# Residual path of the second layer: early store to the output, accumulating output DMA, and a smaller pool for the x tiles

A Trainium2 kernel in Tile, reviewed for correctness before it was run.

## The reference

~~~python
import numpy as np
import jax
import jax.numpy as jnp
def _softmax(x, axis=-1):
    return jax.nn.softmax(x, axis=axis)
def _gelu(x):
    return jax.nn.gelu(x, approximate=True)
def _silu(x):
    return jax.nn.silu(x)
def _sigmoid(x):
    return jax.nn.sigmoid(x)
def _layernorm(x, axis=-1, eps=1e-5):
    m = jnp.mean(x, axis=axis, keepdims=True)
    v = jnp.var(x, axis=axis, keepdims=True)
    return (x - m) / jnp.sqrt(v + eps)
def _scatter_add(tgt, idx, src, axis=0):
    return tgt.at[idx].add(src)
def _segment_sum(src, seg, n):
    return jax.ops.segment_sum(src, seg, n)
kernel_name = 'mk_adj_preln_d2_adj_512_15693a'
def setup_inputs(seed: int = 0):
    np.random.seed(seed)
    _w = jnp.asarray
    def _rec_inputs():
        import jax
        import jax.numpy as jnp
        _gk = jax.random.key(seed)
        x = 7.22e-05 + 1 * jax.random.normal(jax.random.fold_in(_gk, 1), (128, 128, 512), jnp.float32)
        _w = (1.0 + jnp.arange(128, dtype=jnp.float32)) ** -0.5
        _w = _w / _w.mean()
        _pij = jnp.clip(0.125 * _w[:, None] * _w[None, :], 0.0, 1.0)
        _a = jax.random.uniform(jax.random.fold_in(_gk, 2), (128, 128)) < _pij
        _af = _a.astype(jnp.float32)
        adj = _af
        return x, adj
    x, adj = _rec_inputs()
    def _L0_gnn_setup():
        import jax, jax.numpy as jnp
        import numpy as np
        B, N, D = (8, 2048, 512)
        key = jax.random.key(seed)
        k1, k2, k3, k4, k5 = jax.random.split(key, 5)
        neuron_states = jax.random.normal(k1, (B, N, D), dtype=jnp.float32)
        adjacency = jax.random.randint(k2, (N, N), 0, 2).astype(jnp.float32)
        scale = 1.0 / np.sqrt(D)
        Wq = jax.random.normal(k3, (D, D), dtype=jnp.float32) * scale
        Wk = jax.random.normal(k4, (D, D), dtype=jnp.float32) * scale
        Wv = jax.random.normal(k5, (D, D), dtype=jnp.float32) * scale
        return {'neuron_states': neuron_states, 'adjacency': adjacency, 'Wq': Wq, 'Wk': Wk, 'Wv': Wv}
    _L0_gnn_all = _L0_gnn_setup()
    _L0_gnn_in = {k: v for k, v in _L0_gnn_all.items() if k in ('Wq', 'Wk', 'Wv', )}
    del _L0_gnn_all
    def _L1_gnn_setup():
        import jax, jax.numpy as jnp
        import numpy as np
        B, N, D = (4, 2048, 512)
        H, HD = (8, 64)
        key = jax.random.key(seed)
        ks = jax.random.split(key, 6)
        x = jax.random.normal(ks[0], (B, N, D), dtype=jnp.float32)
        adj = (jax.random.uniform(ks[1], (N, N)) < 0.1).astype(jnp.float32)
        adj = jnp.maximum(adj, jnp.eye(N, dtype=jnp.float32))
        s = 0.02
        Wq = jax.random.normal(ks[2], (D, H * HD), dtype=jnp.float32) * s
        Wk = jax.random.normal(ks[3], (D, H * HD), dtype=jnp.float32) * s
        Wv = jax.random.normal(ks[4], (D, H * HD), dtype=jnp.float32) * s
        bq = jnp.zeros((H * HD,), dtype=jnp.float32)
        bk = jnp.zeros((H * HD,), dtype=jnp.float32)
        bv = jnp.zeros((H * HD,), dtype=jnp.float32)
        return {'x': x, 'adj': adj, 'Wq': Wq, 'bq': bq, 'Wk': Wk, 'bk': bk, 'Wv': Wv, 'bv': bv}
    _L1_gnn_all = _L1_gnn_setup()
    _L1_gnn_in = {k: v for k, v in _L1_gnn_all.items() if k in ('Wq', 'bq', 'Wk', 'bk', 'Wv', 'bv', )}
    del _L1_gnn_all
    return {
        "x": x,
        "adj": adj,
        "L0_gnn_Wq": _L0_gnn_in["Wq"],
        "L0_gnn_Wk": _L0_gnn_in["Wk"],
        "L0_gnn_Wv": _L0_gnn_in["Wv"],
        "L1_gnn_Wq": _L1_gnn_in["Wq"],
        "L1_gnn_bq": _L1_gnn_in["bq"],
        "L1_gnn_Wk": _L1_gnn_in["Wk"],
        "L1_gnn_bk": _L1_gnn_in["bk"],
        "L1_gnn_Wv": _L1_gnn_in["Wv"],
        "L1_gnn_bv": _L1_gnn_in["bv"],
    }
def reference(x, adj, L0_gnn_Wq, L0_gnn_Wk, L0_gnn_Wv, L1_gnn_Wq, L1_gnn_bq, L1_gnn_Wk, L1_gnn_bk, L1_gnn_Wv, L1_gnn_bv):
    import jax
    import jax.numpy as jnp
    def _L0_gnn_ref(neuron_states, adjacency, Wq, Wk, Wv):
        import jax, jax.numpy as jnp
        import numpy as np
        B, N, D = (8, 2048, 512)
        q = jnp.einsum('bnd,ed->bne', neuron_states, Wq)
        k = jnp.einsum('bnd,ed->bne', neuron_states, Wk)
        v = jnp.einsum('bnd,ed->bne', neuron_states, Wv)
        rel = jnp.einsum('bnd,bmd->bnm', q, k)
        rel = adjacency.T[None, :, :] * rel
        rel = rel / jnp.linalg.norm(rel, axis=2, keepdims=True)
        return jnp.einsum('bnm,bmd->bnd', rel, v)
    def _L1_gnn_ref(x, adj, Wq, bq, Wk, bk, Wv, bv):
        import jax, jax.numpy as jnp
        import numpy as np
        B, N, D = (4, 2048, 512)
        H, HD = (8, 64)
        b, n, _ = x.shape
        q = (x @ Wq + bq).reshape(b, n, H, HD)
        k = (x @ Wk + bk).reshape(b, n, H, HD)
        v = (x @ Wv + bv).reshape(b, n, H, HD)
        scores = jnp.einsum('bihd,bjhd->bhij', q, k) / jnp.sqrt(jnp.float32(HD))
        mask = jnp.where(adj == 0, jnp.float32(-1000000000.0), jnp.float32(0.0))
        scores = scores + mask[None, None, :, :]
        weights = jax.nn.softmax(scores, axis=-1)
        out = jnp.einsum('bhij,bjhd->bihd', weights, v)
        return out.reshape(b, n, H * HD)
    h = jnp.maximum(_layernorm(x, axis=-1), 0.0)
    x = x + _L0_gnn_ref(h, adj, L0_gnn_Wq, L0_gnn_Wk, L0_gnn_Wv)
    h = jnp.maximum(_layernorm(x, axis=-1), 0.0)
    x = x + _L1_gnn_ref(h, adj, L1_gnn_Wq, L1_gnn_bq, L1_gnn_Wk, L1_gnn_bk, L1_gnn_Wv, L1_gnn_bv)
    return x
_drawn_inputs = setup_inputs
def setup_inputs(seed=0):
    import zlib
    import numpy as np
    out = dict(_drawn_inputs(seed))
    spreads = {'L1_gnn_bq': (0.0, 0.8), 'L1_gnn_bk': (0.0, 0.8), 'L1_gnn_bv': (0.0, 0.1)}
    factors = {'L1_gnn_Wq': 8.0, 'L1_gnn_Wk': 8.0}
    for name, (base, spread) in spreads.items():
        noise = np.random.default_rng([zlib.crc32(name.encode()), seed]).standard_normal(out[name].shape)
        drawn = base * np.exp(spread * noise) if base else spread * noise
        out[name] = jnp.asarray(drawn.astype(out[name].dtype))
    for name, factor in factors.items():
        out[name] = (out[name] * factor).astype(out[name].dtype)
    return out
~~~

## The kernel before

This version passed the check below.

~~~python
from contextlib import ExitStack
import concourse.bass as bass
import concourse.tile as tile
from concourse import mybir
from concourse.bass import ts
from concourse.masks import make_identity
from concourse._compat import with_exitstack
F32 = mybir.dt.float32
AF = mybir.ActivationFunctionType
ALU = mybir.AluOpType
AX = mybir.AxisListType
P = 128
G = 4
EPS = 1e-5
NEG = -1.0e9
@with_exitstack
def kernel_body(
    ctx: ExitStack,
    tc: tile.TileContext,
    x: bass.AP,
    adj: bass.AP,
    wq0: bass.AP,
    wk0: bass.AP,
    wv0: bass.AP,
    wq1: bass.AP,
    bq1: bass.AP,
    wk1: bass.AP,
    bk1: bass.AP,
    wv1: bass.AP,
    bv1: bass.AP,
    out: bass.AP,
):
    nc = tc.nc
    B, N, D = x.shape
    assert N == P and B % G == 0
    KD = D // P
    H, HD = 8, 64
    NH = KD
    NG = B // G
    HF = D // 2
    PSUM = bass.MemoryType.PSUM
    const = ctx.enter_context(tc.tile_pool(name="const", bufs=1))
    xpool = ctx.enter_context(tc.tile_pool(name="xpool", bufs=12))
    hpool = ctx.enter_context(tc.tile_pool(name="hpool", bufs=1))
    ppool = ctx.enter_context(tc.tile_pool(name="ppool", bufs=1))
    rpool = ctx.enter_context(tc.tile_pool(name="rpool", bufs=4))
    npool = ctx.enter_context(tc.tile_pool(name="npool", bufs=3))
    tpool = ctx.enter_context(tc.tile_pool(name="tpool", bufs=2))
    wpool = ctx.enter_context(tc.tile_pool(name="wpool", bufs=3))
    work = ctx.enter_context(tc.tile_pool(name="work", bufs=2))
    small = ctx.enter_context(tc.tile_pool(name="small", bufs=8))
    scratch = ctx.enter_context(
        tc.tile_pool(name="scratch", bufs=4, space=bass.MemoryType.DRAM)
    )
    ps_mm = ctx.enter_context(tc.tile_pool(name="ps_mm", bufs=4, space=PSUM))
    ps_s = ctx.enter_context(tc.tile_pool(name="ps_s", bufs=1, space=PSUM))
    ps_o = ctx.enter_context(tc.tile_pool(name="ps_o", bufs=2, space=PSUM))
    x_tiles = {}
    def load(g: int, b: int, queue):
        xb = xpool.tile([P, D], F32, tag="xb", name=f"xb_{g}_{b}")
        queue.dma_start(xb, x[g * G + b])
        x_tiles[g, b] = xb
    ident = const.tile([P, P], F32, tag="ident", name="ident")
    make_identity(nc, ident)
    ones = const.tile([P, 32], F32, tag="ones", name="ones")
    nc.vector.memset(ones, 1.0)
    mhalf = const.tile([P, G], F32, tag="mhalf", name="mhalf")
    nc.vector.memset(mhalf, -0.5)
    W11, W21, W22, T1, T2, T3, T4N = range(7)
    wc = {
        n: const.tile([P, 7, 2, HF], F32, tag=f"wc_{n}", name=f"wc_{n}") for n in ("a", "v0", "q", "k", "v1")
    }
    def sums(n: str, w12, eng):
        c = wc[n]
        eng.tensor_tensor(c[:, T1], w12, c[:, W11], ALU.subtract)
        eng.tensor_tensor(c[:, T2], c[:, W22], c[:, T1], ALU.subtract)
        eng.tensor_tensor(c[:, T3], c[:, W22], w12, ALU.subtract)
        eng.tensor_tensor(c[:, T4N], c[:, W21], c[:, T2], ALU.subtract)
    raw = {}
    for name, w, tag in (("q", wq0, "pq"), ("k", wk0, "pk"), ("v", wv0, "pv0")):
        raw[name] = ppool.tile([P, KD, D], F32, tag=tag, name=f"raw_{name}")
    for k in range(KD):
        for name, w, queue in (("q", wq0, nc.scalar), ("k", wk0, nc.sync)):
            queue.dma_start(raw[name][:, k, :], w[ts(k, P), :])
    for b in range(G):
        load(0, b, nc.sync)
    adj_sb = const.tile([P, P], F32, tag="adj", name="adj_sb")
    nc.sync.dma_start(adj_sb, adj)
    nc.sync.dma_start(raw["v"], wv0.rearrange("(k p) d -> p k d", p=P))
    mask = const.tile([P, P], F32, tag="mask", name="mask")
    bq_sb = const.tile([P, NH], F32, tag="bq", name="bq_sb")
    bk_sb = const.tile([P, NH], F32, tag="bk", name="bk_sb")
    bv_sb = const.tile([P, H * HD], F32, tag="bv", name="bv_sb")
    w12 = {}
    def place(n: str, m: int, ps, w12, copy):
        copy(wc[n][:, W11 if m < 2 else W21, m % 2, :], ps[:, 0:HF])
        copy(w12[:, m, :] if m < 2 else wc[n][:, W22, m % 2, :], ps[:, HF:D])
    def weights0(between):
        a12 = rpool.tile([P, 2, HF], F32, tag="r", name="a12")
        idle = ps_o.tile([P, P], F32, tag="po", name="idle")
        for _ in range(16):
            nc.tensor.transpose(idle, ident, ident)
        pa = [ps_mm.tile([P, D], F32, tag="mm", name=f"pa_{m}") for m in range(KD)]
        for k in range(KD):
            for m in range(KD):
                nc.tensor.matmul(
                    pa[m], lhsT=raw["q"][:, k, ts(m, P)], rhs=raw["k"][:, k, :],
                    start=(k == 0), stop=(k == KD - 1),
                )
            if k == KD - 2:
                between()
        for m in range(KD):
            place("a", m, pa[m], a12, nc.vector.tensor_copy)
        sums("a", a12, nc.vector)
    def weights_v0():
        v12 = rpool.tile([P, 2, HF], F32, tag="r", name="v12")
        for m in range(KD):
            pt = ps_mm.tile([P, KD, P], F32, tag="mm", name=f"pwv_{m}")
            for k in range(KD):
                nc.tensor.transpose(pt[:, k, :], raw["v"][:, k, ts(m, P)], ident)
            place("v0", m, pt.rearrange("p k e -> p (k e)"), v12, nc.scalar.copy)
        w12["v0"] = v12
        nc.vector.tensor_scalar(mask, adj_sb, 0.0, NEG, ALU.is_equal, ALU.mult)
    def load1():
        for name, w in (("q", wq1), ("k", wk1), ("v1", wv1)):
            wr = w.rearrange("(k p) d -> p k d", p=P)
            nc.gpsimd.dma_start(
                wc[name][:, W11 : W21 + 1].rearrange("p h k d -> p (h k) d"), wr[:, :, 0:HF]
            )
            nc.gpsimd.dma_start(wc[name][:, W22], wr[:, 2:4, HF:D])
            w12[name] = wpool.tile([P, 2, HF], F32, tag="wT", name=f"w12_{name}")
            nc.gpsimd.dma_start(w12[name], wr[:, 0:2, HF:D])
        nc.gpsimd.dma_start(bq_sb, bq1.rearrange("(e p) -> p e", p=P))
        nc.gpsimd.dma_start(bk_sb, bk1.rearrange("(e p) -> p e", p=P))
        nc.gpsimd.dma_start(bv_sb, bv1.partition_broadcast(P))
    class Weights1:
        def scale(self):
            SC = HD**-0.5
            nc.scalar.mul(wc["q"][:, 0:3], wc["q"][:, 0:3], SC)
            nc.scalar.mul(w12["q"], w12["q"], SC)
            nc.scalar.mul(bq_sb, bq_sb, SC)
        def sumw(self):
            sums("v0", w12["v0"], nc.gpsimd)
        def loadx(self):
            for b in range(G):
                load(2, b, nc.gpsimd)
        def sumq(self):
            sums("q", w12["q"], nc.vector)
        def sumk(self):
            sums("k", w12["k"], nc.vector)
        def sumv(self):
            sums("v1", w12["v1"], nc.gpsimd)
    EN = mybir.EngineType
    TB, BK = 4, 32
    def send_blocks(src, n: int, name: str):
        f = 8 * BK // n
        d = scratch.tile([n, P, TB, f], F32, tag=f"d{n}", name=f"d_{name}")
        nc.scalar.dma_start(d.rearrange("n p j f -> p n (j f)"), src.rearrange("p n j f -> p n (j f)"))
        return d
    def fetch_blocks(d, n: int, name: str):
        u = tpool.tile([P, n * TB, 8 * BK // n], F32, tag="u", name=f"u_{name}")
        dv = d.rearrange("n (i q) j f -> j q (n i) f", q=BK)
        for j in range(TB):
            nc.sync.dma_start(u[j * BK : (j + 1) * BK], dv[j])
        return u
    class Product:
        def __init__(self, layer, n: str, dest, turned: bool, bias=None, name: str = ""):
            self.h, self.c, self.dest, self.turned = layer, wc[n], dest, turned
            self.bias, self.name, self.ps, self.r = bias, name, {}, {}
        def quarter(self, i, j):
            if self.turned:
                return self.dest[:, 2 * j : 2 * j + 2, i * HF : (i + 1) * HF]
            return self.dest[:, 2 * i : 2 * i + 2, j * HF : (j + 1) * HF]
        def mm(self, bank: str, w: int, xs, first: bool):
            if first:
                self.ps[bank] = ps_mm.tile([P, 2, HF], F32, tag="mm", name=f"{self.name}_{bank}")
            ps = self.ps[bank]
            for m in range(2):
                for k in range(2):
                    ws, xk = self.c[:, w, k, :], xs[:, k, :]
                    lhsT, rhs = (ws[:, ts(m, P)], xk) if self.turned else (xk[:, ts(m, P)], ws)
                    nc.tensor.matmul(
                        ps[:, m, :], lhsT=lhsT, rhs=rhs,
                        start=first and m == 0 and k == 0, stop=k == 1, skip_group_check=True,
                    )
            return ps
        def copy(self, to, ps, j):
            if self.bias is None:
                nc.scalar.copy(to, ps)
            elif self.turned:
                for m in range(2):
                    nc.scalar.activation(
                        to[:, m, :], ps[:, m, :], AF.Identity,
                        bias=self.bias[:, 2 * j + m : 2 * j + m + 1],
                    )
            else:
                row = self.bias[:, j * HF : (j + 1) * HF]
                nc.vector.tensor_tensor(to, ps, row[:, None, :].to_broadcast([P, 2, HF]), ALU.add)
        def keep(self, key: str, ps, j):
            self.r[key] = rpool.tile([P, 2, HF], F32, tag="r", name=f"{self.name}_{key}")
            self.copy(self.r[key], ps, j)
        def add(self, i, j, ps, key: str):
            nc.vector.tensor_tensor(self.quarter(i, j), ps, self.r.pop(key), ALU.add)
        def P1(self):
            self.keep("r1", self.mm("x", W11, self.h.x11, True), 0)
        def P2(self):
            self.add(0, 0, self.mm("y", W21, self.h.x12, True), "r1")
        def P5(self):
            self.keep("r5", self.mm("z", T1, self.h.s[0], True), 1)
        def P6(self):
            self.keep("r2", self.mm("x", T2, self.h.s[1], False), 1)
        def P3(self):
            self.add(0, 1, self.mm("z", W22, self.h.s[3], False), "r2")
        def P7(self):
            self.add(1, 1, self.mm("x", T3, self.h.s[2], False), "r5")
        def P4(self):
            self.copy(self.quarter(1, 0), self.mm("x", T4N, self.h.x22, False), 0)
    class Layer:
        n: int
        def __init__(self, g: int):
            n, self.g = self.n, g
            self.mv = small.tile([P, G, 2], F32, tag=f"mv{n}", bufs=2, name=f"mv{n}_{g}")
            self.rstd = small.tile([P, G], F32, tag=f"rstd{n}", bufs=2, name=f"rstd{n}_{g}")
            self.shift = small.tile([P, G], F32, tag=f"shift{n}", bufs=2, name=f"shift{n}_{g}")
            self.half, self.d, self.u = {}, {}, {}
        def load(self, b):
            if (self.g, b) not in x_tiles:
                load(self.g, b, nc.gpsimd)
        def stat(self, b):
            n, g = self.n, self.g
            st = small.tile([P, 6], F32, tag=f"st{n}", name=f"st{n}_{g}_{b}")
            nc.vector.bn_stats(st, x_tiles[g, b])
            nc.vector.bn_aggr(self.mv[:, b, :], st)
        def inv(self, i):
            two = slice(2 * i, 2 * i + 2)
            mean, rstd, shift = self.mv[:, two, 0], self.rstd[:, two], self.shift[:, two]
            nc.gpsimd.tensor_scalar(rstd, self.mv[:, two, 1], EPS, None, ALU.add)
            nc.gpsimd.tensor_tensor(rstd, rstd, mhalf[:, 0:2], ALU.pow)
            nc.gpsimd.tensor_scalar(shift, mean, -1.0, None, ALU.mult)
            nc.gpsimd.tensor_tensor(shift, shift, rstd, ALU.mult)
        def hn(self, i):
            n, g = self.n, self.g
            hn = npool.tile([P, 2, TB, KD, BK], F32, tag="e", name=f"hn{n}_{g}_{i}")
            for r in range(2):
                b = 2 * i + r
                nc.scalar.activation(
                    hn[:, r], x_tiles[g, b].rearrange("p (k j q) -> p j k q", j=TB, q=BK), AF.Relu,
                    bias=self.shift[:, b : b + 1], scale=self.rstd[:, b : b + 1],
                )
            self.d[i] = send_blocks(hn.rearrange("p n j k q -> p n j (k q)"), 2, f"h{n}_{g}_{i}")
        def rd(self, i):
            self.u[i] = fetch_blocks(self.d.pop(i), 2, f"h{self.n}_{self.g}_{i}")
        def T(self, i):
            half = self.half_tile(i)
            nc.vector.transpose(
                half.rearrange("p k (t i) -> p t k i", i=BK),
                self.u.pop(i).rearrange("p t (k q) -> p t k q", q=BK),
            )
        def hn_pe(self, i):
            hn = npool.tile([P, 2, KD, P], F32, tag="e", name=f"hn_{i}")
            for r in range(2):
                b = 2 * i + r
                nc.scalar.activation(
                    hn[:, r].rearrange("p k q -> p (k q)"), x_tiles[self.g, b], AF.Relu,
                    bias=self.shift[:, b : b + 1], scale=self.rstd[:, b : b + 1],
                )
            self.d[i] = hn
        def turn_pe(self, i):
            half, hn = self.half_tile(i), self.d.pop(i)
            for r in range(2):
                pt = ps_o.tile([P, KD, P], F32, tag="po", name=f"pt_{2 * i + r}")
                for k in range(KD):
                    nc.tensor.transpose(pt[:, k, :], hn[:, r, k, :], ident)
                nc.scalar.copy(half[:, :, ts(r, P)], pt)
        def half_tile(self, i):
            n, g = self.n, self.g
            half = hpool.tile([P, KD, HF], F32, tag=f"h{n}{i}", name=f"h{n}_{g}_{i}")
            self.half[i] = half
            if i == 0:
                self.x11, self.x12 = half[:, 0:2, :], half[:, 2:4, :]
            else:
                self.x21, self.x22 = half[:, 0:2, :], half[:, 2:4, :]
            return half
        def sumA(self):
            n, g = self.n, self.g
            self.s = {
                i: hpool.tile([P, 2, HF], F32, tag=f"s{n}{i}", name=f"s{n}_{g}_{i}")
                for i in ((0, 1, 2, 3) if n == 0 else (0, 1, 3))
            }
            if n:
                self.s[2] = self.x21
            nc.vector.tensor_tensor(self.s[0], self.x21, self.x22, ALU.add)
            nc.vector.tensor_tensor(self.s[1], self.s[0], self.x11, ALU.subtract)
        def sumB(self):
            nc.vector.tensor_tensor(self.s[3], self.x12, self.s[1], ALU.subtract)
            nc.vector.tensor_tensor(self.s[2], self.x11, self.x21, ALU.subtract)
        def turned(self, k, b):
            return self.half[b // 2][:, k, ts(b % 2, P)]
    class Layer0(Layer):
        n = 0
        def start(self):
            g = self.g
            self.gT = ppool.tile([P, KD, G * P], F32, tag="pgv", name=f"gT_{g}")
            self.v = ppool.tile([P, G, D], F32, tag="pv0", name=f"v0_{g}")
            self.po = {}
            self.G = Product(self, "a", self.gT, True, name=f"pg_{g}")
            self.V = Product(self, "v0", self.v, False, name=f"pv0_{g}")
        def R(self):
            pr = ps_o.tile([P, G, P], F32, tag="po", name=f"pr_{self.g}")
            for b in range(G):
                for k in range(KD):
                    nc.tensor.matmul(
                        pr[:, b, :], lhsT=self.turned(k, b), rhs=self.gT[:, k, ts(b, P)],
                        start=(k == 0), stop=(k == KD - 1),
                    )
            self.pr = pr
        def mask_rel(self):
            pr = self.pr
            self.rel = work.tile([P, G, P], F32, tag="rel", bufs=1, name=f"rel_{self.g}")
            nc.vector.tensor_tensor(
                self.rel, pr, adj_sb[:, None, :].to_broadcast([P, G, P]), ALU.mult
            )
        def square(self):
            self.sq = rpool.tile([P, G, P], F32, tag="r", name=f"sq_{self.g}")
            nc.scalar.activation(
                self.sq.rearrange("p c (b q) -> p b c q", q=BK),
                self.rel.rearrange("p b (c q) -> p b c q", q=BK),
                AF.Square,
            )
        def N(self):
            pn = self.V.ps["y"].rearrange("p m (b q) -> p (m b) q", q=BK)[:, 0:G, :]
            for c in range(TB):
                nc.tensor.matmul(
                    pn[c * BK : (c + 1) * BK, :, :], lhsT=ones, rhs=self.sq[:, c, :],
                    start=True, stop=True, skip_group_check=True,
                )
        def norms(self):
            self.rn = small.tile([P, G], F32, tag="rn", name=f"rn_{self.g}")
            sums = small.tile([P, G, BK], F32, tag="sums", bufs=1, name=f"sums_{self.g}")
            nc.vector.transpose(sums.rearrange("p b q -> p (b q)"), self.V.ps["y"].rearrange("p m h -> p (m h)")[:, 0:P])
            nc.gpsimd.tensor_tensor(self.rn, sums[:, :, 0], mhalf, ALU.pow)
        def O(self, b):
            po = ps_o.tile([P, D], F32, tag="po", name=f"po0_{self.g}_{b}")
            nc.tensor.matmul(po, lhsT=self.rel[:, b, :], rhs=self.v[:, b, :], start=True, stop=True)
            self.po[b] = po
        def xO(self, b):
            po = self.po.pop(b)
            xb = x_tiles[self.g, b]
            nc.vector.scalar_tensor_tensor(xb, po, self.rn[:, b : b + 1], xb, ALU.mult, ALU.add)
    class Layer1(Layer):
        n = 1
        def start(self):
            g = self.g
            self.qT = ppool.tile([P, NH, G * P], F32, tag="pq", name=f"qT_{g}")
            self.kT = ppool.tile([P, NH, G * P], F32, tag="pk", name=f"kT_{g}")
            self.Q = Product(self, "q", self.qT, True, bq_sb, name=f"pq_{g}")
            self.K = Product(self, "k", self.kT, True, bk_sb, name=f"pk_{g}")
            self.rs, self.wT, self.ps, self.nmax, self.po, self.e = {}, {}, {}, {}, {}, {}
            self.half_s = {}
            self.dw, self.uw, self.total, self.do, self.uo = {}, {}, {}, {}, {}
        def start_v(self):
            self.v = ppool.tile([P, G, D], F32, tag="pgv", name=f"v1_{self.g}")
            self.V = Product(self, "v1", self.v, False, bv_sb, name=f"pv1_{self.g}")
        def S(self, b):
            g = self.g
            if b == 1 or (b == 3 and g == NG - 1):
                half = [ps_o.tile([P, NH, P], F32, tag="po", name=f"pso_{g}_{r}") for r in range(2)]
            else:
                pss = ps_s.tile([P, 2, NH, P], F32, tag="ps", name=f"pss_{g}_{b}")
                half = [pss[:, r] for r in range(2)]
                self.ps[b] = pss.rearrange("p r k j -> p (r k) j")
            self.half_s[b] = half
            for k in range(NH):
                for r in range(2):
                    rows = slice(r * HD, (r + 1) * HD)
                    nc.tensor.matmul(
                        half[r][:, k, :],
                        lhsT=self.qT[rows, k, ts(b, P)], rhs=self.kT[rows, k, ts(b, P)],
                        start=True, stop=True,
                    )
        def mk(self, b):
            self.add_mask(b)
            self.mx(b)
        def add_mask(self, b):
            sc = self.ps[b]
            nc.vector.tensor_tensor(sc, sc, mask[:, None, :].to_broadcast([P, H, P]), ALU.add)
        def mx(self, b):
            g, sc = self.g, self.ps[b]
            self.nmax[b] = small.tile([P, H], F32, tag="nmax", bufs=2, name=f"nmax_{g}_{b}")
            nc.vector.tensor_reduce(self.nmax[b], sc, AX.X, ALU.max, negate=True)
        def ex(self, b):
            g, sc, nmax = self.g, self.ps.pop(b), self.nmax.pop(b)
            self.total[b] = small.tile([P, H], F32, tag="total", bufs=4, name=f"total_{g}_{b}")
            e = npool.tile([P, TB, H, BK], F32, tag="e", name=f"e_{g}_{b}")
            for i in range(H):
                nc.scalar.activation(
                    e[:, :, i, :], sc[:, i, :].rearrange("p (j q) -> p j q", q=BK), AF.Exp,
                    bias=nmax[:, i : i + 1], accum_out=self.total[b][:, i : i + 1],
                )
            self.dw[b] = send_blocks(e.rearrange("p j h q -> p (j h q)").rearrange(
                "p (n j f) -> p n j f", n=1, j=TB), 1, f"w_{g}_{b}")
        def wr(self, b):
            self.uw[b] = fetch_blocks(self.dw.pop(b), 1, f"w_{self.g}_{b}")
        def wt(self, b):
            g = self.g
            self.rs[b] = small.tile([P, H], F32, tag="rs", bufs=8, name=f"rs_{g}_{b}")
            nc.vector.reciprocal(self.rs[b], self.total.pop(b))
            self.wT[b] = wpool.tile([P, H, P], F32, tag="wT", name=f"wT_{g}_{b}")
            nc.vector.transpose(
                self.wT[b].rearrange("p h (t i) -> p t h i", i=BK),
                self.uw.pop(b).rearrange("p t (h q) -> p t h q", q=BK),
            )
        def ex_h(self, b, r):
            g, sc, nmax = self.g, self.half_s[b][r], self.nmax[b]
            if r == 0:
                self.total[b] = small.tile([P, H], F32, tag="total", bufs=4, name=f"total_{g}_{b}")
                self.e[b] = npool.tile([P, TB, H, BK], F32, tag="e", name=f"e_{g}_{b}")
            e = self.e[b]
            for k in range(NH):
                i = r * NH + k
                nc.scalar.activation(
                    e[:, :, i, :], sc[:, k, :].rearrange("p (j q) -> p j q", q=BK), AF.Exp,
                    bias=nmax[:, i : i + 1], accum_out=self.total[b][:, i : i + 1],
                )
            if r == 1:
                self.dw[b] = send_blocks(self.e.pop(b).rearrange("p j h q -> p (j h q)").rearrange(
                    "p (n j f) -> p n j f", n=1, j=TB), 1, f"w_{g}_{b}")
        def exC(self, b):
            self.ex_h(b, 0)
        def exD(self, b):
            self.ex_h(b, 1)
        def mk_r(self, b, r):
            sc = self.half_s[b][r]
            nc.vector.tensor_tensor(sc, sc, mask[:, None, :].to_broadcast([P, NH, P]), ALU.add)
            if r == 0:
                self.nmax[b] = small.tile([P, H], F32, tag="nmax", bufs=2, name=f"nmax_{self.g}_{b}")
            nc.vector.tensor_reduce(
                self.nmax[b][:, r * NH : (r + 1) * NH], sc, AX.X, ALU.max, negate=True
            )
        def ex_r(self, b, r):
            g, sc, nmax = self.g, self.half_s[b][r], self.nmax[b]
            if r == 0:
                self.total[b] = small.tile([P, H], F32, tag="total", bufs=4, name=f"total_{g}_{b}")
                self.e[b] = npool.tile([P, H, P], F32, tag="e", name=f"en_{g}_{b}")
            for i in range(r * NH, (r + 1) * NH):
                nc.scalar.activation(
                    self.e[b][:, i, :], sc[:, i - r * NH, :], AF.Exp,
                    bias=nmax[:, i : i + 1], accum_out=self.total[b][:, i : i + 1],
                )
        def tw(self, b):
            g = self.g
            self.wT[b] = wpool.tile([P, H, P], F32, tag="wT", name=f"wT_{g}_{b}")
            for r in range(2):
                pt = ps_mm.tile([P, NH, P], F32, tag="mm", name=f"pw_{g}_{b}_{r}")
                for k in range(NH):
                    nc.tensor.transpose(pt[:, k, :], self.e[b][:, r * NH + k, :], ident)
                nc.scalar.copy(self.wT[b][:, r * NH : (r + 1) * NH, :], pt)
            self.rs[b] = small.tile([P, H], F32, tag="rs", bufs=8, name=f"rs_{g}_{b}")
            nc.vector.reciprocal(self.rs[b], self.total.pop(b))
        def An(self, b):
            wT, self.po[b] = self.wT.pop(b), []
            parts = 2 if b == G - 1 else 1
            n = NH // parts
            for t in range(parts):
                pool, tag = (ps_mm, "mm") if b % 2 else (ps_o, "po")
                po = pool.tile([P, 2 * n * HD], F32, tag=tag, name=f"pn1_{self.g}_{b}_{t}")
                for k in range(n):
                    for r in range(2):
                        i = 2 * (t * n + k) + r
                        nc.tensor.matmul(
                            po[:, ts(2 * k + r, HD)], lhsT=wT[:, r * NH + t * n + k, :],
                            rhs=self.v[:, b, ts(i, HD)], start=True, stop=True,
                        )
                self.po[b].append(po)
        def fin(self, b):
            g, xb, rs, pos = self.g, x_tiles.pop((self.g, b)), self.rs.pop(b), self.po.pop(b)
            o = work.tile([P, D], F32, tag="o", name=f"o_{g}_{b}")
            n = NH // len(pos)
            for t, po in enumerate(pos):
                cols = slice(2 * t * n * HD, 2 * (t + 1) * n * HD)
                nc.vector.tensor_tensor(
                    o[:, cols].rearrange("p (k r d) -> p k r d", k=n, r=2),
                    po.rearrange("p (k r d) -> p k r d", k=n, r=2),
                    rs.rearrange("p (r k) -> p k r", r=2)[:, t * n : (t + 1) * n, :, None].to_broadcast(
                        [P, n, 2, HD]
                    ),
                    ALU.mult,
                )
                (nc.vector if b >= G - 2 else nc.gpsimd).tensor_tensor(
                    xb[:, cols], xb[:, cols], o[:, cols], ALU.add
                )
                (nc.scalar if b == G - 2 else nc.sync).dma_start(out[g * G + b][:, cols], xb[:, cols])
        def mkA(self, b):
            self.mk_r(b, 0)
        def mkB(self, b):
            self.mk_r(b, 1)
        def exA(self, b):
            self.ex_r(b, 0)
        def exB(self, b):
            self.ex_r(b, 1)
        def A(self, i):
            for b in range(2 * i, 2 * i + 2):
                wT = self.wT.pop(b)
                po = ps_o.tile([P, NH, P], F32, tag="po", name=f"po1_{self.g}_{b}")
                for k in range(NH):
                    for r in range(2):
                        nc.tensor.matmul(
                            po[r * HD : (r + 1) * HD, k, :],
                            lhsT=self.v[:, b, ts(2 * k + r, HD)], rhs=wT[:, r * NH + k, :],
                            start=True, stop=True,
                        )
                self.po[b] = po
        def oc(self, i):
            g = self.g
            oT = npool.tile([P, 2, TB, NH, BK], F32, tag="e", name=f"oT_{g}_{i}")
            for n in range(2):
                nc.scalar.copy(oT[:, n], self.po.pop(2 * i + n).rearrange("p k (j q) -> p j k q", q=BK))
            self.do[i] = send_blocks(oT.rearrange("p n j k q -> p n j (k q)"), 2, f"o_{g}_{i}")
        def rdo(self, i):
            self.uo[i] = fetch_blocks(self.do.pop(i), 2, f"o_{self.g}_{i}")
        def ot(self, i):
            g, u = self.g, self.uo.pop(i)
            for n in range(2):
                b = 2 * i + n
                xb = x_tiles.pop((g, b))
                o = work.tile([P, NH, TB, BK], F32, tag="o", name=f"o_{g}_{b}")
                nc.vector.transpose(
                    o.rearrange("p k t q -> p t k q"),
                    u[:, n * TB : (n + 1) * TB].rearrange("p t (k q) -> p t k q", q=BK),
                )
                heads = o.rearrange("p k t q -> p k (t q)").rearrange("p k (r d) -> p k r d", r=2)
                nc.vector.tensor_tensor(
                    heads, heads,
                    self.rs.pop(b).rearrange("p (r k) -> p k r", r=2)[:, :, :, None].to_broadcast(
                        [P, NH, 2, HD]
                    ),
                    ALU.mult,
                )
                nc.gpsimd.tensor_tensor(xb, xb, o.rearrange("p k t q -> p (k t q)"), ALU.add)
                nc.gpsimd.dma_start(out[g * G + b], xb)
    FIRST = """
        m.sumA m.sumB m.start f.stat0 f.stat1 f.inv0 m.G.P1 m.G.P2 f.stat2 f.stat3 f.inv1 w.sumw m.G.P5 f.hn0 f.rd0 m.G.P6
        w.scale m.G.P3 m.V.P1 f.hn1 f.rd1 w.sumv w.loadx m.G.P7 m.V.P2 w.sumq m.G.P4 m.V.P5
        m.R m.mask_rel m.square f.T0 m.V.P6 m.V.P3 m.N m.norms m.V.P7 m.O0 m.xO0 m.O1 m.xO1 n.stat0 n.stat1
        n.inv0 m.V.P4 n.hn0 n.rd0 f.T1 f.start f.G.P1 f.sumA m.O2 m.xO2 m.O3 m.xO3 n.stat2 n.stat3 n.inv1
        f.G.P5 f.sumB f.G.P6 n.hn1 n.rd1 f.G.P3 f.G.P7 n.T0 f.G.P2 f.G.P4 w.sumk n.T1 n.start
    """.split()
    SECOND = """
        l.Q.P1 l.sumA l.Q.P2 l.sumB l.K.P1 l.K.P2 l.Q.P5 l.Q.P6 f.load0 f.load1 l.Q.P3 l.K.P5 l.K.P6 l.Q.P7
        l.K.P3 l.K.P7 l.S0 l.mk0 f.load2 f.load3 l.Q.P4 l.K.P4 l.ex0 l.wr0 m.V.P1 f.stat0 f.stat1 f.inv0
        m.V.P2 m.V.P5 m.R m.mask_rel m.square f.stat2 f.stat3 f.inv1 m.V.P6 l.S1 m.N l.S2 l.mkA1 m.norms l.exC1
        l.mkB1 l.exD1 l.wr1 l.wt0 m.V.P3 l.add_mask2 m.V.P7 m.O0 m.xO0 m.O1 m.xO1 n.stat0 n.stat1 n.inv0
        m.V.P4 l.mx2 n.hn0 n.rd0 l.exC2 l.exD2 l.wr2 l.start_v l.V.P1 m.O2 m.xO2 m.O3 m.xO3 n.stat2 n.stat3 n.inv1
        l.V.P2 l.wt1 l.V.P5 n.hn1 n.rd1 l.V.P6
        l.V.P3 n.T0 l.V.P7 l.S3 l.A0 l.mk3 l.oc0 l.wt2 l.V.P4 l.ex3 n.T1 n.start
    """.split()
    ORDER = """
        l.Q.P1 p.rdo0 l.sumA l.Q.P2 p.wr3 m.hn0 l.sumB l.K.P1 m.rd0 l.K.P2 p.ot0 l.Q.P5 l.Q.P6 m.hn1 m.rd1
        l.Q.P3 l.Q.P7 p.wt3 m.T0 l.K.P5 l.K.P6 l.Q.P4 f.load0 f.load1 l.K.P3
        l.K.P7 m.T1 m.sumA m.sumB m.start m.G.P1 l.K.P4 m.G.P2 l.S0 p.A1 l.mk0 p.oc1 p.rdo1 m.G.P5 m.G.P6
        l.ex0 l.wr0 m.G.P3 m.V.P1 m.G.P7 p.ot1 m.V.P2 f.stat0 f.stat1 f.inv0 m.G.P4 m.V.P5
        l.wt0 f.load2 f.load3 m.R m.mask_rel m.square m.V.P6 l.S1 m.N l.S2 l.mkA1 m.norms l.exC1 l.mkB1 l.exD1
        l.wr1 m.V.P3 l.add_mask2 m.V.P7 m.O0 m.xO0 m.O1 m.xO1 n.stat0 n.stat1 n.inv0 m.V.P4 l.mx2
        n.hn0 n.rd0 l.exC2 l.exD2 l.wr2 l.start_v l.V.P1 m.O2 m.xO2 m.O3 m.xO3 n.stat2 n.stat3 n.inv1
        l.V.P2 l.wt1 l.V.P5 n.hn1 n.rd1 l.V.P6 f.stat2 f.stat3 f.inv1
        l.V.P3 n.T0 l.V.P7 l.S3 l.A0 l.mk3 l.oc0 l.wt2 l.V.P4 l.ex3 n.T1 n.start
    """.split()
    LAST = """
        l.Q.P1 p.rdo0 l.sumA l.Q.P2 p.wr3 l.sumB l.K.P1 l.K.P2 p.ot0 l.Q.P5 l.Q.P6 l.Q.P3 p.wt3 l.K.P5 l.K.P6
        p.A1 p.oc1 p.rdo1 l.K.P3 l.Q.P7 l.S0 l.mk0 l.K.P7 l.ex0 l.wr0 l.Q.P4 p.ot1 l.K.P4 l.S1 l.mkA1 l.exC1
        l.start_v l.V.P1 l.mkB1 l.exD1 l.wr1 l.V.P2 l.wt0 l.V.P5 l.S2 l.S3 l.add_mask2 l.mx2 l.exA2 l.exB2 l.V.P6
        l.mkA3 l.exA3 l.V.P3 l.V.P7 l.tw2 l.wt1 l.mkB3 l.exB3 l.V.P4 l.An0 l.fin0 l.An1 l.fin1 l.tw3 l.An2 l.fin2
        l.An3 l.fin3
    """.split()
    def run(order, **who):
        for step in order:
            name, *path = step.split(".")
            at = who.get(name)
            if at is None:
                continue
            if len(path) == 2:
                getattr(getattr(at, path[0]), path[1])()
            elif path[0][-1].isdigit():
                getattr(at, path[0][:-1])(int(path[0][-1]))
            else:
                getattr(at, path[0])()
    with tc.manual_schedule(engines={EN.PE, EN.SP, EN.Pool, EN.DVE, EN.Activation}):
        p, l, m = None, None, Layer0(0)
        for b in range(G):
            m.stat(b)
        m.inv(0)
        m.inv(1)
        for b in range(G):
            load(1, b, nc.gpsimd)
        load1()
        m.hn_pe(0)
        m.hn_pe(1)
        f = Layer0(1)
        weights0(lambda: m.turn_pe(0))
        m.turn_pe(1)
        weights_v0()
        for g in range(NG):
            n = Layer1(g)
            if g:
                f = Layer0(g + 1) if g + 1 < NG else None
            run((FIRST, SECOND, ORDER)[min(g, 2)], p=p, l=l, m=m, n=n, f=f, w=Weights1())
            p, l, m = l, n, f
        run(LAST, p=p, l=l)
_INS = [
    "x", "adj", "L0_gnn_Wq", "L0_gnn_Wk", "L0_gnn_Wv",
    "L1_gnn_Wq", "L1_gnn_bq", "L1_gnn_Wk", "L1_gnn_bk", "L1_gnn_Wv", "L1_gnn_bv",
]
def kernel(**inputs):
    import numpy as _np
    import concourse.bacc as _bacc
    import concourse.tile as _tile
    from concourse import mybir as _mybir
    from concourse.bass_utils import run_bass_kernel_spmd as _run
    nc = _bacc.Bacc("TRN2", target_bir_lowering=False, num_devices=1)
    arrays, args = {}, []
    for name in _INS:
        a = _np.ascontiguousarray(inputs[name])
        arrays[f"in_{name}_dram"] = a
        args.append(
            nc.dram_tensor(f"in_{name}_dram", a.shape, _mybir.dt.from_np(a.dtype), kind="ExternalInput").ap()
        )
    shape = inputs["x"].shape
    out = nc.dram_tensor("out_0_dram", shape, _mybir.dt.float32, kind="ExternalOutput").ap()
    with _tile.TileContext(nc) as tc:
        kernel_body(tc, *args, out)
    r = _run(nc, [arrays], core_ids=[0])
    return r.results[0]["out_0_dram"]
~~~

## The change

The change stops holding each group's residual tile in SBUF until the attention output is ready. Once layer 1's normalised copy has been made, the residual goes to `out` straight away and the x tile is given up. `ot` then adds the attention result to `out` with an accumulating DMA, which removes the Pool addition. With shorter lifetimes two groups of x tiles should suffice, so `xpool` shrinks from 12 to 8 buffers, and one reduction in `LAST` moves behind a product step.

~~~diff
--- before.py
+++ after.py
@@ -39,9 +39,9 @@
     NG = B // G
     HF = D // 2
     PSUM = bass.MemoryType.PSUM
     const = ctx.enter_context(tc.tile_pool(name="const", bufs=1))
-    xpool = ctx.enter_context(tc.tile_pool(name="xpool", bufs=12))
+    xpool = ctx.enter_context(tc.tile_pool(name="xpool", bufs=8))
     hpool = ctx.enter_context(tc.tile_pool(name="hpool", bufs=1))
     ppool = ctx.enter_context(tc.tile_pool(name="ppool", bufs=1))
     rpool = ctx.enter_context(tc.tile_pool(name="rpool", bufs=4))
     npool = ctx.enter_context(tc.tile_pool(name="npool", bufs=3))
@@ -247,8 +247,11 @@
                     hn[:, r], x_tiles[g, b].rearrange("p (k j q) -> p j k q", j=TB, q=BK), AF.Relu,
                     bias=self.shift[:, b : b + 1], scale=self.rstd[:, b : b + 1],
                 )
             self.d[i] = send_blocks(hn.rearrange("p n j k q -> p n j (k q)"), 2, f"h{n}_{g}_{i}")
+            if n and g < NG - 1:
+                for b in range(2 * i, 2 * i + 2):
+                    nc.gpsimd.dma_start(out[g * G + b], x_tiles.pop((g, b)))
         def rd(self, i):
             self.u[i] = fetch_blocks(self.d.pop(i), 2, f"h{self.n}_{self.g}_{i}")
         def T(self, i):
             half = self.half_tile(i)
@@ -521,9 +524,8 @@
         def ot(self, i):
             g, u = self.g, self.uo.pop(i)
             for n in range(2):
                 b = 2 * i + n
-                xb = x_tiles.pop((g, b))
                 o = work.tile([P, NH, TB, BK], F32, tag="o", name=f"o_{g}_{b}")
                 nc.vector.transpose(
                     o.rearrange("p k t q -> p t k q"),
                     u[:, n * TB : (n + 1) * TB].rearrange("p t (k q) -> p t k q", q=BK),
@@ -535,10 +537,9 @@
                         [P, NH, 2, HD]
                     ),
                     ALU.mult,
                 )
-                nc.gpsimd.tensor_tensor(xb, xb, o.rearrange("p k t q -> p (k t q)"), ALU.add)
-                nc.gpsimd.dma_start(out[g * G + b], xb)
+                nc.gpsimd.dma_start(out[g * G + b], o.rearrange("p k t q -> p (k t q)"), accum_op=ALU.add)
     FIRST = """
         m.sumA m.sumB m.start f.stat0 f.stat1 f.inv0 m.G.P1 m.G.P2 f.stat2 f.stat3 f.inv1 w.sumw m.G.P5 f.hn0 f.rd0 m.G.P6
         w.scale m.G.P3 m.V.P1 f.hn1 f.rd1 w.sumv w.loadx m.G.P7 m.V.P2 w.sumq m.G.P4 m.V.P5
         m.R m.mask_rel m.square f.T0 m.V.P6 m.V.P3 m.N m.norms m.V.P7 m.O0 m.xO0 m.O1 m.xO1 n.stat0 n.stat1
@@ -567,9 +568,9 @@
     """.split()
     LAST = """
         l.Q.P1 p.rdo0 l.sumA l.Q.P2 p.wr3 l.sumB l.K.P1 l.K.P2 p.ot0 l.Q.P5 l.Q.P6 l.Q.P3 p.wt3 l.K.P5 l.K.P6
         p.A1 p.oc1 p.rdo1 l.K.P3 l.Q.P7 l.S0 l.mk0 l.K.P7 l.ex0 l.wr0 l.Q.P4 p.ot1 l.K.P4 l.S1 l.mkA1 l.exC1
-        l.start_v l.V.P1 l.mkB1 l.exD1 l.wr1 l.V.P2 l.wt0 l.V.P5 l.S2 l.S3 l.add_mask2 l.mx2 l.exA2 l.exB2 l.V.P6
+        l.start_v l.V.P1 l.mkB1 l.exD1 l.wr1 l.V.P2 l.wt0 l.V.P5 l.S2 l.S3 l.add_mask2 l.V.P6 l.mx2 l.exA2 l.exB2
         l.mkA3 l.exA3 l.V.P3 l.V.P7 l.tw2 l.wt1 l.mkB3 l.exB3 l.V.P4 l.An0 l.fin0 l.An1 l.fin1 l.tw3 l.An2 l.fin2
         l.An3 l.fin3
     """.split()
     def run(order, **who):
~~~

## The check

The check is the build for the chip, then a run in the instruction-level simulator with its race detector on. The run must end, and the outputs must be finite and agree with the reference within bounds. The ways it can end:

A. it passes
B. a data race: two accesses to the same memory (SBUF, PSUM or DRAM) that nothing orders, a PSUM bank conflict among them
C. a semaphore race: a wait that different increments can meet, or an increment or clear that is not ordered with a wait and can change what the wait sees
D. deadlock or hang: instructions wait on each other for ever, whether the build finds the cycle, the simulator stops, or the run times out
E. NaN or inf turns up in an output or on the way
F. wrong values: finite, but they differ from the reference by more than the check allows
G. a read of memory that was never written or still holds another tile's data, or an access out of bounds
H. the build refuses the kernel: no space, an operand or instruction that the hardware rules do not allow, or a check of the builder such as low-precision accumulation
I. the chip stops the program with an error

## The review, before the run

**x tile slots, start of the kernel (least trusted).** `xpool` now has `bufs=8`, and each group takes `G = 4` tiles of tag `xb`.
- Group 0 takes four slots through `load(0, b, nc.sync)`.
- Group 1 takes four more through `load(1, b, nc.gpsimd)`. All eight are now held.
- `FIRST` still contains `w.loadx`, which runs `load(2, b, nc.gpsimd)` four times. These are tiles 9 to 12, so `xb_2_0` needs a slot given back by an earlier tile.

The earliest release is `xb_0_0`, after its last accessor. That accessor is now the new `nc.gpsimd.dma_start(out[g * G + b], x_tiles.pop((g, b)))` in `n.hn0`. In `FIRST`, `n.hn0` comes after `w.loadx`, with `m.O0 m.xO0 m.O1 m.xO1 n.stat0 n.stat1 n.inv0` between them. Group 1's tiles live longer still.

All five engines, `EN.Pool` among them, are inside `tc.manual_schedule(...)`, so Pool should keep the written order. Pool reaches the load of `xb_2_0` and waits for a slot. The store that would free it stands later in the same Pool stream.

A second cycle runs through compute. `m.norms` uses `nc.gpsimd.tensor_tensor(self.rn, ...)` and `n.inv0` runs on gpsimd, both behind the blocked load. `xO0` needs `rn`, and `hn0` needs `rstd` and `shift`. Nothing on another engine can release group 0.

With 12 buffers those loads took the third set of slots and never waited. Tile needs the slot at the first write, which is this DMA, so the build should find the cycle.

**x tile slots, steady state.** In `ORDER`, `f.load0` to `f.load3` bring in group g+1. The stores of group g-1 were issued in the previous run. Live tiles are groups g and g+1, eight in all, which fits. In `SECOND` the `f.load` steps are skipped when `w.loadx` has already filled `x_tiles`. Only the prefetch in `FIRST` exceeds the count.

**`out` in DRAM.** The plain store in `hn` and the add in `ot` touch the same rows. The Trainium skill's page "DMA: Bandwidth & Descriptors" says that sharing a queue does not order them and that an accumulating DMA must wait for the earlier DMA's semaphore.
- For most groups, the load that reuses the slot makes Pool wait for the store before `ot`.
- For group NG-2 no later load reuses the slot, so ordering rests on Tile tracking `out`. This is a secondary race risk.

**Accumulating DMA.** It is issued from gpsimd, fp32 to fp32, with each output element named once. The same skill page ties accumulation to that path, so this is legal. The view `o.rearrange("p k t q -> p (k t q)")` gives the same columns the old addition used.

**Lifetimes of `x_tiles` entries.** `stat` of layer 1 precedes the matching `hn`: `n.stat0 n.stat1` before `n.hn0`, and `n.stat2 n.stat3` before `n.hn1`. `xO` comes earlier still. The guard `g < NG - 1` keeps the last group's tiles for `fin`, and `ot` runs only for groups up to NG-2. There is no missing key and no double pop.

**`hn` and the store.** Both only read the tile. The store follows the DVE update in `xO` through the tile's dependency.

**`work` tag `o`.** It has two buffers, and the accumulate DMA is a tracked reader, so reuse waits.

**`LAST` reorder.** `l.V.P6` moves ahead of `l.mx2`. PE order is unchanged. DVE now does the bias add of P6 before the reduction, and P6 on PE waits on nothing behind `mx2`. The `r` pool holds at most r5 and r2 here, out of four.

**Numerics.** The fp32 addition is the same and only its place moves. SBUF use falls, so space is not a concern.

Chances: A 4%, B 4%, C 1%, D 86%, E 0.5%, F 1.5%, G 1%, H 1.5%, I 0.5%.

Forecast: D

## The result

The version deadlocked.

~~~text
DeadlockException: Deadlock detected!
Tile xb_2_0_401 (needed by I-402, InstDMACopy from kernel.py::61) is waiting for a slot of tag 'xb' of pool 'xpool' (bufs=8); all of that tag's slots are held by xb_0_0_121, xb_0_1_123, xb_0_2_125, xb_0_3_127, xb_1_0_161, xb_1_1_163, xb_1_2_165, xb_1_3_167.
Tile po0_0_2_533 (needed by I-534, InstMatmult from kernel.py::347) is waiting for a slot of tag 'po' of pool 'ps_o' (bufs=2); all of that tag's slots are held by po0_0_0_483, po0_0_1_486.
If the tiles on a line above must be live at the same time, raise bufs= for their tag or give some of them another tag.
  line 630, in kernel: with _tile.TileContext(nc) as tc:
~~~

## The repair

A later version passed the same check. Against the failing version:

~~~diff
--- before.py
+++ after.py
@@ -541,7 +541,7 @@
                 nc.gpsimd.dma_start(out[g * G + b], o.rearrange("p k t q -> p (k t q)"), accum_op=ALU.add)
     FIRST = """
         m.sumA m.sumB m.start f.stat0 f.stat1 f.inv0 m.G.P1 m.G.P2 f.stat2 f.stat3 f.inv1 w.sumw m.G.P5 f.hn0 f.rd0 m.G.P6
-        w.scale m.G.P3 m.V.P1 f.hn1 f.rd1 w.sumv w.loadx m.G.P7 m.V.P2 w.sumq m.G.P4 m.V.P5
+        w.scale m.G.P3 m.V.P1 f.hn1 f.rd1 w.sumv m.G.P7 m.V.P2 w.sumq m.G.P4 m.V.P5
         m.R m.mask_rel m.square f.T0 m.V.P6 m.V.P3 m.N m.norms m.V.P7 m.O0 m.xO0 m.O1 m.xO1 n.stat0 n.stat1
         n.inv0 m.V.P4 n.hn0 n.rd0 f.T1 f.start f.G.P1 f.sumA m.O2 m.xO2 m.O3 m.xO3 n.stat2 n.stat3 n.inv1
         f.G.P5 f.sumB f.G.P6 n.hn1 n.rd1 f.G.P3 f.G.P7 n.T0 f.G.P2 f.G.P4 w.sumk n.T1 n.start
~~~

## Why

**The count.** The change cuts `xpool` to `bufs=8`, and every x tile uses tag `xb`. Group 0 takes four slots through `load(0, b, nc.sync)` and group 1 takes four through `load(1, b, nc.gpsimd)`. All eight are then held. `FIRST` still runs `w.loadx`, whose body is `load(2, b, nc.gpsimd)` for four values of `b`, so it asks for tiles 9 to 12. The first of them is `xb_2_0`, the tile in the tool's message, and the eight holders listed are exactly groups 0 and 1.

**Code order.** In `FIRST` the waiter comes first: `w.loadx` stands right after `w.sumv`. The first release comes later. Group 0's last accessor in the new code is the store in `hn`, `nc.gpsimd.dma_start(out[g * G + b], x_tiles.pop((g, b)))`, reached first at `n.hn0`, for `b` 0 and 1. Both the load and the store are issued from Pool, and Pool is one of the engines inside `tc.manual_schedule(...)`, which keeps the written order. So the load waits for a slot that only a later instruction of its own engine can free. Group 1's tiles are released later still, in the run after `FIRST`.

**The way through compute.** The store also depends on work stuck behind the load. `m.norms` writes `self.rn` with `nc.gpsimd.tensor_tensor`, and `n.inv0` is all gpsimd. Without `rn`, `xO0` and `xO1` on DVE cannot run.

**The second line of the message follows from this.** `O0` and `O1` fill the two `po` slots of `ps_o`, and only `xO0` and `xO1` read them out. `O2`, later in `FIRST`, asks for `po0_0_2` and finds both held. This is a consequence, not a second fault. The repair leaves `ps_o` at two buffers, and that version passed.

**Why the version before passed.** With `bufs=12`, tiles 9 to 12 were the third set of slots and `w.loadx` waited for no slot.

**The repair.** It removes one word, `w.loadx`, from `FIRST`. `load1()` and the other Pool work are untouched. Group 2 is now loaded by `f.load0` to `f.load3` in `SECOND`, where `f` is `Layer0(2)` and the test `(self.g, b) not in x_tiles` is true. By then `n.hn0` and `n.hn1` of `FIRST` have issued group 0's stores on Pool, so the waiter now follows the holder's release. Each load also precedes the `f.stat` step that reads it. In `ORDER` the same shape holds: group g+1 takes the slots of group g-1, stored in the previous run. At most eight x tiles are live.

This cures the fault rather than silencing the check, because the demand really falls to eight. The method `loadx` stays in the class, unused.

**Lines that have nothing to do with it.** The accumulating DMA in `ot`, the early store itself and the moved `l.V.P6` in `LAST` are all in the version that passed. So is `bufs=8`. In this version it is at fault only together with the prefetch.

**Not settled.** Putting `bufs=12` back with the new store in place should also remove the wait, but it was not run. The cost in time of loading group 2 later is not shown.

## On a chip

The build stops here, so no program reaches a chip. Were a Pool stream in this order emitted with that wait, it would hang: the Trainium skill's "PSUM — Partial Sum Buffer" page gives GpSimdE's queue as strict FIFO, and "Debugging Trainium Hangs" names unsatisfiable waits as a cause of hangs. No run on a chip is shown.

## The review in hindsight

The forecast was right, in cause as well as letter. The deciding step was counting the `xb` tiles by writer, four plus four plus four against eight. It then placed `w.loadx` against `n.hn0` in `FIRST` and saw that "The store that would free it stands later in the same Pool stream." It named the tile the tool later named, `xb_2_0`, and explained why 12 buffers had hidden the problem.

It also named the route through `rn`, `rstd` and `shift`, but did not carry it on to PE. `xO0` and `xO1` are the only readers of the two `po` tiles, so `O2` had to stall as well, and that is the second line of the message. The omission did not affect the forecast.

Its secondary worry, that the plain store and the accumulate to `out` might not be ordered for the last such group, did not materialise. The repaired version keeps both DMAs and passed the check with the race detector on.

## What to carry to other kernels

When a pool's `bufs` is cut because lifetimes became shorter, count the live tiles in the start-up phase as well as in the steady state. A prefetch written for the larger pool may still be there.

For each request beyond the slot count, find the instruction that frees a slot and check that it neither stands later than the request in a fixed order on the same engine nor depends on work stuck behind the request. If the request and the release sit on the same engine in a fixed order with the request first, and no other holder can give up its slot before then, nothing can break the wait. When a deadlock message lists several tiles, look for the one whose stall explains the others before raising any count.
